# A change to a kernel

A Trainium2 kernel in raw Bass. Each change is traced through the code before it is run; then its result is given, and at the end why.

## The inputs

The reference program's inputs, by name, type and shape:

~~~text
x: float32 [16, 256, 256]
ctx_1024: float32 [16, 77, 256]
L0_xattn_Wq: float32 [256, 256]
L0_xattn_bq: float32 [256]
L0_xattn_Wkv: float32 [256, 512]
L0_xattn_bkv: float32 [512]
L0_xattn_Wp: float32 [256, 256]
L0_xattn_bp: float32 [256]
L0_ffn_ln_g: float32 [256]
L0_ffn_ln_b: float32 [256]
L0_ffn_router_w: float32 [256, 8]
L0_ffn_eg: float32 [8, 256]
L0_ffn_eb: float32 [8, 256]
L0_ffn_W1: float32 [8, 256, 1024]
L0_ffn_b1: float32 [8, 1024]
L0_ffn_W2: float32 [8, 256, 1024]
L0_ffn_b2: float32 [8, 1024]
L0_ffn_Wo: float32 [8, 1024, 256]
L0_ffn_bo: float32 [8, 256]
~~~

## The kernel

This version passes the check below. Parts that the changes do not touch are left out, as marked.

~~~python
from contextlib import ExitStack
import numpy as np
import concourse.bass as bass
from concourse import mybir
from concourse.alu_op_type import AluOpType as ALU
F32 = mybir.dt.float32
F32R = mybir.dt.float32r
BF16 = mybir.dt.bfloat16
I32 = mybir.dt.int32
U32 = mybir.dt.uint32
ACTF = mybir.ActivationFunctionType
AXX = mybir.AxisListType.X
P = 128
BATCH, SEQ, D = 16, 256, 256
CTX = 77
HEADS, HD = 16, 16
# ... lines 17 to 20 left out
TOKENS = BATCH * SEQ
NT = TOKENS // P
PAIRS = NT // 2
DC = D // P
HC = HIDDEN // P
HPC = HEADS // DC
HPB = HPC // 2
HALF = HPB * HD
# ... lines 29 to 96 left out
    after = j + 2 if kinds[0:2] == "HQ" else j + 1
# ... lines 98 to 151 left out
PR, ZR = 4, 5
MV = 4
SCALE = 1.0 / float(np.sqrt(HD))
FIRST_ROUND, OVERLAP = -5, NT
LAST_ROUND = NT + 8
LATE_GATES = PAIRS - 3
SCORES_OF_BATCH = 8
KEY_PIECES = 3 * HPC
def misc_turns():
    order = []
    for i in range(FIRST_ROUND, LAST_ROUND + 1):
        even, nb = i % 2 == 0, i // 2 + 1
        batch = 0 <= nb < BATCH
        uses = [("attn", i - 2)] if 0 <= i - 2 < NT else []
        uses += [("k", nb // 2)] if batch and even and nb % 2 == 0 else []
        uses += [("v", nb)] if batch and even else []
        uses += [("q", nb)] if batch and not even else []
        uses += [("logits", i - 5)] if 0 <= i - 5 < NT else []
        uses += [("proj", i - 2)] if 0 <= i - 2 < NT else []
        uses += [("place", i // 2 - 4)] if even and 0 <= i // 2 - 4 < PAIRS else []
        uses += [("xn", i + 3)] if 0 <= i + 3 < NT else []
        uses += [("xf", i - 4)] if 0 <= i - 4 < NT else []
        uses += [("rows", 0), ("rows", 1)] if i == NT - 2 else []
        order += [(i, u) for u in uses]
    turns, last, side = {}, [None, None], 0
    for i, u in order:
        side = 1 if i >= OVERLAP + LAG else 1 - side
        turns[u] = (side, last[side])
        last[side] = u
    return turns, last
def build(nc, a, out):
    with ExitStack() as ctx:
        scope = [ctx]
        def sb(name, shape, dt=F32):
            return scope[-1].enter_context(nc.sbuf_tensor(name, shape, dt))
        def sem(name):
            return ctx.enter_context(nc.semaphore(name))
        def sems(name, n):
            return [sem(f"{name}{i}") for i in range(n)]
        z_rows = nc.dram_tensor("z_rows", [EXPERTS * CAP, ZW], F32, kind="Internal").ap()
        v_flat = nc.dram_tensor("v_flat", [BATCH, KEYS, VW], F32, kind="Internal").ap()
        f_const, f_bv, f_rows, f_wk, f_wv, f_wq, f_wp, f_router = (
            sem(n) for n in ("f_const", "f_bv", "f_rows", "f_wk", "f_wv", "f_wq", "f_wp",
                             "f_router"))
        f_x, f_ctx = sems("f_x", XR), sems("f_ctx", 2)
        f_kblocks, f_vstore, f_vload = (sems(n, 2) for n in ("f_kblocks", "f_vstore", "f_vload"))
        f_x1, f_put = sems("f_x1_", 3), sems("f_put", ZR)
        f_dump, f_pad, f_scatter = sem("f_dump"), sem("f_pad"), sem("f_scatter")
        f_raw, f_whole = sems("f_raw", 3), sems("f_whole", 2)
        f_par, f_zg = sems("f_par", PR), sems("f_zg", 2)
        (bq_ready, setup_ready, half_ready, zeros_ready, ones_ready, mv_ready, blocks_ready) = (
            sem(n) for n in ("bq_ready", "setup_ready", "half_ready", "zeros_ready",
                             "ones_ready", "mv_ready", "blocks_ready"))
        (x_summed, x_var, xn_made, xb_made, x1_made, x1_summed, x1_var, y_made,
         xf_part, xf_made, xf_summed, xf_var, z_made, rstd_step, rstd_made) = (
# ... lines 207 to 215 stand in the diff
            sem(n) for n in ("k_out", "k_high", "xn_t_out", "q_out", "q_high",
                             "exp_made", "probs_t_out", "attn_t_out", "xf_t_out", "logits_out"))
        (k_mm, v_mm, xn_t_mm, q_mm, scores_mm, probs_t_mm, values_mm, attn_t_mm, proj_mm,
         xf_t_mm, logits_mm, place_mm) = (
            sem(n) for n in ("k_mm", "v_mm", "xn_t_mm", "q_mm", "scores_mm",
                             "probs_t_mm", "values_mm", "attn_t_mm", "proj_mm", "xf_t_mm",
                             "logits_mm", "place_mm"))
        (picked, chosen_made, both_made, cum_made, gap_made, gap_exp, gate_sum_made, g1_made,
         g2_made, marked, place_read, slot_made, totals_out, table_step, early_known, pads_known,
         full_known, half_known, quarter_known) = (
            sem(n) for n in ("picked", "chosen_made", "both_made", "cum_made", "gap_made",
                             "gap_exp", "gate_sum_made", "g1_made", "g2_made", "marked",
                             "place_read", "slot_made", "totals_out", "table_step",
                             "early_known", "pads_known", "full_known", "half_known",
                             "quarter_known"))
        (w_high, w_low, rows_t_mm, rows_scaled, rows_high, rows_low, gate_mm, up_mm, down_mm,
         gate_out, gate_clipped, silu_made, hid_made, hid_clipped, hid_high, hid_low, y_added,
         y_clipped, y_scaled, last_mm, last_added, last_clipped, first_found, part_gates, gate_known, token_kept) = (
            sem(n) for n in ("w_high", "w_low", "rows_t_mm", "rows_scaled", "rows_high",
                             "rows_low", "gate_mm", "up_mm", "down_mm", "gate_out",
                             "gate_clipped", "silu_made", "hid_made", "hid_clipped", "hid_high",
                             "hid_low", "y_added", "y_clipped", "y_scaled", "last_mm", "last_added", "last_clipped",
                             "first_found",
                             "part_gates", "gate_known", "token_kept"))
        banks = [ctx.enter_context(nc.psum_tensor(f"bank{i}", [P, 512], F32)) for i in range(8)]
        const = sb("const", [P, C_END])
        ident = const[:, C_IDENT:C_IDENT + P]
        iota = const[:, C_IOTA:C_IOTA + P]
        half = sb("half", [P, 3])
        no_sums = sb("no_sums", [1, EXPERTS])
        silu_loaded = sb("silu_loaded", [P, 1])
        count1 = sb("count1", [1, EXPERTS])
        count2 = sb("count2", [1, EXPERTS])
        over = sb("over", [1, EXPERTS, 16])
        (n_full1, end1, start1, taken1, halves, rest, pairs, end2, start2, taken2, left, end3,
         start3, row0, quarters, odd, end4, start4, taken4, last_row) = (
             sb(n, [1, EXPERTS]) for n in (
             "n_full1", "end1", "start1", "taken1", "halves", "rest", "pairs", "end2", "start2",
             "taken2", "left", "end3", "start3", "row0", "quarters", "odd", "end4", "start4",
             "taken4", "last_row"))
        begun = sb("begun", [1, MAX_HALF, EXPERTS])
        ended = sb("ended", [1, MAX_HALF, EXPERTS])
        row_in = sb("row_in", [1, MAX_HALF, EXPERTS])
        expert_f = sb("expert_f", [1, MAX_HALF])
        tables = {}
        for name, n in (("early", N_EARLY), ("full", N_LATE), ("half", MAX_HALF),
                        ("quarter", N_QUARTER)):
            tables[name] = (sb(f"{name}_expert", [1, n], I32), sb(f"{name}_row", [1, n], I32))
        tile_count = sb("tile_count", [1, 1], I32)
        pad_at = sb("pad_at", [1, EXPERTS], I32)
        par = [sb(f"par{i}", [P, X_END]) for i in range(PR)]
        bo_row = [sb(f"bo_row{i}", [P, D]) for i in range(PR)]
        is_first = sb("is_first", [P, 2, 4])
        gate = [sb(f"gate{i}", [P, 4]) for i in range(4)]
        token = [sb(f"token{i}", [P, 4], I32) for i in range(4)]
# ... lines 271 to 287 left out
        xn_t = [sb(f"xn_t{i}", [P, DC, SEQ]) for i in range(2)]
        q_t = sb("q_t", [P, DC, SEQ])
# ... lines 290 to 292 left out
        k_lo = [part[0][:, 2, :, :].rearrange("p c n -> p (c n)")[
            :, 0:DC * 2 * HPB * CTX].rearrange("p (m g h k) -> p m g h k", m=DC, g=2, h=HPB)
                for part in (wh, wl)]
        q_parts = [sb(f"q_parts{i}", [P, DC, 2, SEQ], F32R) for i in range(2)]
# ... lines 297 to 315 left out
        z = [sb(f"z{i}", [P, 2, ZW]) for i in range(ZR)]
# ... lines 317 to 332 left out
        both = sb("both", [P, NT, EXPERTS], BF16)
# ... lines 334 to 352 left out
        misc_read = {"attn": lambda i: (attn_t_out, i + 1),
                     "q": lambda b: (q_out, 2 * b + 2), "proj": lambda i: (x1_made, i + 1),
                     "xn": lambda i: (xn_t_out, i + 1), "logits": lambda i: (logits_out, i + 1),
                     "k": lambda b: (k_out, 2 * b + 2), "v": lambda b: (v_added, b + 1),
# ... lines 357 to 376 left out
        def puts(s, upto):
            return 64 * ((upto - s + ZR - 1) // ZR)
# ... lines 379 to 392 left out
        def sync_program(e):
# ... lines 394 to 403 left out
            def spread_keys(b):
                e.wait_ge(k_low, b // 2 + 1)
# ... lines 406 to 409 left out
                for h in range(HPC):
                    g, j = divmod(h, HPB)
                    part = slice(h * HD, (h + 1) * HD)
                    other = slice((1 - g) * HALF + j * HD, (1 - g) * HALF + (j + 1) * HD)
                    for rows_of, dst, w in ((part, k_hi, 0), (other, k_hi, 0), (part, k_lo, 1)):
                        e.dma_start(dst[b % 2][rows_of, :, g, j, :].bitcast(F32),
                                    k_parts[part, w, :, b % 2, :].bitcast(F32)).then_inc(
                                        f_kblocks[b % 2], 16)
            def store_values(b):
                e.wait_ge(v_added, b + 1)
                e.dma_start(v_flat[b].rearrange("(h k) d -> k h d", h=HEADS),
                            v_sb[b % 2][:, :, :]).then_inc(f_vstore[b % 2], 16)
            def load_values(b):
                e.wait_ge(f_vstore[b % 2], 16 * (b // 2 + 1))
                if b >= 2:
                    e.wait_ge(v_spread, 6 * (b - 1))
# ... lines 426 to 517 left out
            def wait_puts(upto):
                for s, fl in enumerate(f_put):
                    e.wait_ge(fl, puts(s, upto))
# ... lines 521 to 589 left out
                    e.wait_ge(fl, 16 * N_QUARTER)
                for s, fl in enumerate(f_par):
                    e.wait_ge(fl, 32 * ((tiles - s + PR - 1) // PR))
                for s, fl in enumerate(f_zg):
                    e.wait_ge(fl, 16 * ((tiles - s + 1) // 2))
                e.wait_ge(f_scatter, 16 * SUB0[tiles])
            for j in range(2, 4):
                tile(j)
            e.wait_ge(half_known, 1)
            count = e.value_load(tile_count[0:1, 0:1], min_val=MIN_TILES, max_val=MAX_TILES)
            tiles_from(e, 4, count, tile, ending)
        def pool_program(e):
            steps, kept = [0], [0]
            def stepped(instruction):
                steps[0] += 1
                instruction.then_inc(rstd_step, 1)
                e.wait_ge(rstd_step, steps[0])
            def make_xf(i):
                e.wait_ge(y_made, i + 1)
                if i == 0:
                    e.wait_ge(f_rows, 32)
                if i >= XFR:
                    e.wait_ge(xf_t_mm, i - XFR + 1)
                    e.wait_ge(z_made, i - XFR + 1)
                e.tensor_tensor(xf[i % XFR][:, :], y[i % 2][:, :], g_row, ALU.mult).then_inc(
                    xf_part, 1)
                e.wait_ge(xf_part, i + 1)
                e.tensor_tensor(xf[i % XFR][:, :], xf[i % XFR][:, :], b_row, ALU.add).then_inc(
                    xf_made, 1)
            def roots(r):
                q = r % MV
                if 0 <= r + 5 < NT:
                    e.wait_ge(x_var, r + 6)
                if 0 <= r - 2 < NT:
                    e.wait_ge(x1_var, r - 1)
                if 0 <= r - 4 < NT:
                    e.wait_ge(xf_var, r - 3)
                stepped(e.tensor_tensor(root[:, :], mv[:, q, :, 1], const[:, C_ADD:C_ADD + 3],
                                        ALU.add))
                stepped(e.tensor_tensor(root[:, :], root[:, :], half[:, :], ALU.pow))
                late = r - MV
                if 0 <= late + 5 < NT:
                    e.wait_ge(xn_made, late + 6)
                if 0 <= late - 2 < NT:
                    e.wait_ge(y_made, late - 1)
                if 0 <= late - 4 < NT:
                    e.wait_ge(z_made, late - 3)
                stepped(e.tensor_tensor(
                    scale[:, q, :, :], root[:, :].unsqueeze(1).broadcast_to([P, 2, 3]),
                    const[:, C_SIGN:C_SIGN + 6].rearrange("p (s k) -> p s k", s=2), ALU.mult))
                e.tensor_tensor(shift[:, q, :], mv[:, q, :, 0], scale[:, q, 1, :],
                                ALU.mult).then_inc(rstd_made, 1)
            def add_bp(i):
                if i == 0:
                    e.wait_ge(f_wp, 32)
# ... lines 645 to 650 stand in the diff
                    e.wait_ge(values_mm, 2 * b - 2)
                vm = const[:, C_VMASK:C_VMASK + KB * BLOCK_HEADS].rearrange(
                    "p (i j) -> p i j", i=KB)
                for j in range(BLOCK_HEADS):
                    for parts, lo, hi in ((P, 0, KB - 1), (TAIL, KB - 1, KB)):
                        e.tensor_tensor(
                            v_blocks[b % 2][0:parts, lo:hi, j, :], v_rep[b % 2][0:parts, lo:hi, :],
                            vm[0:parts, lo:hi, j:j + 1].broadcast_to([parts, hi - lo, VW]),
                            ALU.mult).then_inc(v_spread, 1)
            def put_rows(p):
                e.wait_ge(slot_made, p + 1)
                e.wait_ge(g2_made, min(p, LATE_GATES) + 1)
                e.wait_ge(marked, 2 * p + 2)
                e.wait_ge(z_made, 2 * p + 2)
                for t in range(2):
                    for k in range(2):
                        e.indirect_dma_start(
                            out=z_rows, out_offset=bass.IndirectOffsetOnAxis(
                                ap=slot[:, 2 * p + t, k:k + 1], axis=0),
                            in_=z[p % ZR][:, t, :], in_offset=None,
                            bounds_check=EXPERTS * CAP - 1, oob_is_err=True).then_inc(
                                f_put[p % ZR], 16)
            for i in range(2):
                for blocks in (k_hi, k_lo):
                    e.memset(blocks[i][:, :, :, :, :].bitcast(F32), 0.0).then_inc(blocks_ready, 1)
            e.memset(half[:, :], -0.5).then_inc(half_ready, 1)
            e.memset(zeros[:, :], 0.0).then_inc(zeros_ready, 1)
            for i in range(2):
                e.memset(v_sb[i][:, :, HD:VW], 1.0).then_inc(ones_ready, 1)
            e.memset(mv[:, :, :, :], 1.0).then_inc(mv_ready, 1)
            e.wait_ge(half_ready, 1)
            e.wait_ge(mv_ready, 1)
            e.wait_ge(f_const, 32)
            def keep(j):
                n, info = SUBS[j], zg[j % 2]
                e.wait_ge(f_zg[j % 2], 16 * (j // 2 + 1))
                e.wait_ge(f_par[j % PR], 32 * (j // PR + 1))
                if j >= 4:
                    e.wait_ge(f_scatter, 16 * SUB0[j - 3])
                    e.wait_ge(y_scaled, SUB0[j - 3])
                e.tensor_copy(token[j % 4][:, 0:n], info[:, 0:n, Z_TOKEN].bitcast(I32)).then_inc(
                    token_kept, 1)
                if j:
                    e.wait_ge(gate_known, j)
                e.tensor_scalar(is_first[:, 0, 0:n], info[:, 0:n, Z_FIRST],
                                par[j % PR][:, X_E:X_E + 1], None, ALU.is_equal).then_inc(
                                    first_found, 1)
                e.tensor_scalar(is_first[:, 1, 0:n], info[:, 0:n, Z_FIRST],
                                par[j % PR][:, X_E:X_E + 1], 1.0, ALU.is_equal,
                                ALU.subtract).then_inc(first_found, 1)
                e.wait_ge(first_found, 2 * j + 2)
                for k, col in enumerate((Z_G1, Z_G2)):
                    e.tensor_tensor(is_first[:, k, 0:n], is_first[:, k, 0:n], info[:, 0:n, col],
                                    ALU.mult).then_inc(part_gates, 1)
                e.wait_ge(part_gates, 2 * j + 2)
                e.tensor_tensor(gate[j % 4][:, 0:n], is_first[:, 0, 0:n], is_first[:, 1, 0:n],
                                ALU.subtract).then_inc(gate_known, 1)
            def scatter(j):
                if j == 0:
                    e.wait_ge(f_dump, 16 * (ROW_HALF // P))
                    for s, fl in enumerate(f_x1):
                        e.wait_ge(fl, 16 * ((NT - s + 2) // 3))
                e.wait_ge(token_kept, j + 1)
                for s in range(SUBS[j]):
                    e.wait_ge(y_scaled, SUB0[j] + s + 1)
                    if j and s == 0:
                        e.wait_ge(f_scatter, 16 * SUB0[j])
                    e.indirect_dma_start(
                        out=out, out_offset=bass.IndirectOffsetOnAxis(
                            ap=token[j % 4][:, s:s + 1], axis=0),
                        in_=yo[j % 2][:, s, :], in_offset=None, bounds_check=ROWS - 1,
                        oob_is_err=True, compute_op=ALU.add).then_inc(f_scatter, 16)
            for i in range(FIRST_ROUND, LAST_ROUND + 1):
                if 0 <= i - 3 < NT:
                    make_xf(i - 3)
                if i % 2 and 0 <= i // 2 + 1 < BATCH:
                    spread_values(i // 2 + 1)
                if i <= NT + 3:
# ... lines 729 to 734 stand in the diff
                if i == NT + 4:
                    put_rows(LATE_GATES - 2)
                    put_rows(LATE_GATES - 1)
                    keep(0)
            for p in range(LATE_GATES, PAIRS):
                put_rows(p)
            def tile(j, more=True):
                if more:
                    keep(j + 1)
                if j:
                    scatter(j - 1)
            def ending(tiles):
                scatter(tiles - 1)
            for j in range(2):
                tile(j)
            e.wait_ge(half_known, 1)
            count = e.value_load(tile_count[0:1, 0:1], min_val=MIN_TILES, max_val=MAX_TILES)
            tiles_from(e, 2, count, tile, ending)
        def act_program(e):
            def keys(t):
                ps = misc_of("k", t)
                e.wait_ge(k_mm, t + 1)
                if t:
                    e.wait_ge(k_low, t)
                    for fl in f_kblocks:
                        e.wait_ge(fl, 16 * KEY_PIECES * t)
                else:
                    e.wait_ge(f_const, 32)
                for m in range(DC):
                    e.activation(k_t[:, m, :, :].rearrange("p s k -> p (s k)"),
                                 ps[:, 2 * m * CTX:2 * (m + 1) * CTX], ACTF.Identity,
                                 bias=qk_bias[:, DC + m:DC + m + 1]).then_inc(k_out, 1)
                e.wait_ge(k_out, 2 * t + 2)
                e.activation(k_parts[:, 0, :, :, :], k_t[:, :, :, :], ACTF.Copy).then_inc(k_high, 1)
            def xn_t_copy(i):
                b, s = divmod(i, 2)
                e.wait_ge(xn_t_mm, i + 1)
                if b >= 2:
                    e.wait_ge(q_mm, b - 1)
                e.activation(xn_t[b % 2][:, :, s * P:(s + 1) * P],
                             misc_of("xn", i)[:, 0:DC * P].rearrange("p (c k) -> p c k", c=DC),
                             ACTF.Copy).then_inc(xn_t_out, 1)
            def queries(b):
                ps = misc_of("q", b)
# ... lines 779 to 784 stand in the diff
                    e.activation(q_t[:, m, :], ps[:, m * SEQ:(m + 1) * SEQ], ACTF.Identity,
                                 bias=bq_scaled[:, m:m + 1], scale=SCALE).then_inc(q_out, 1)
                e.wait_ge(q_out, 2 * b + 2)
                if b >= 2:
                    e.wait_ge(scores_mm, SCORES_OF_BATCH * (b - 1))
                for g in range(2):
                    part = slice(g * HALF, (g + 1) * HALF)
                    e.activation(q_parts[b % 2][part, :, g, :], q_t[part, :, :],
                                 ACTF.Copy).then_inc(q_high, 1)
            def exp_scores(i, m):
                e.wait_ge(less_max, 4 * i + 2 * m + 2)
                part = probs[i % 2][:, m * HPC:(m + 1) * HPC, :]
                e.activation(part, part, ACTF.Exp).then_inc(exp_made, 1)
            def probs_t_copy(i, g):
                ps = trans_bank[(3 * i + g) % 2]
                e.wait_ge(probs_t_mm, 3 * i + g + 1)
                if i >= 2 and g == 0:
                    e.wait_ge(values_mm, i - 1)
                k0 = 4 * g
                if g < 2:
                    e.activation(probs_t[i % 2][:, k0:k0 + 4, :],
                                 ps[:, :].rearrange("p (j k) -> p j k", k=P),
                                 ACTF.Copy).then_inc(probs_t_out, 1)
                else:
                    e.activation(probs_t[i % 2][:, k0, :], ps[:, 0:P], ACTF.Copy)
                    e.activation(probs_t[i % 2][0:TAIL, k0 + 1, :], ps[0:TAIL, P:2 * P],
                                 ACTF.Copy).then_inc(probs_t_out, 1)
            def attn_t_copy(i):
                e.wait_ge(attn_t_mm, i + 1)
                if i >= 2:
                    e.wait_ge(proj_mm, i - 1)
                e.activation(attn_t[i % 2][:, :, :],
                             misc_of("attn", i)[:, 0:DC * P].rearrange("p (c k) -> p c k", c=DC),
                             ACTF.Copy).then_inc(attn_t_out, 1)
            def xf_t_copy(i):
                e.wait_ge(xf_t_mm, i + 1)
                if i >= 2:
                    e.wait_ge(logits_mm, i - 1)
                e.activation(xf_t[i % 2][:, :, :],
                             misc_of("xf", i)[:, 0:DC * P].rearrange("p (c k) -> p c k", c=DC),
                             ACTF.Copy).then_inc(xf_t_out, 1)
            def logits_copy(i):
                e.wait_ge(logits_mm, i + 1)
                if i >= 2:
                    e.wait_ge(best_index, i - 1)
                e.activation(logits[i % 2][:, :], misc_of("logits", i)[:, 0:EXPERTS],
                             ACTF.Copy).then_inc(logits_out, 1)
            def make_xn(i):
                r, q = rstd_of(0, i)
                e.wait_ge(rstd_made, r + 6)
                if i >= 2:
                    e.wait_ge(xn_t_mm, i - 1)
                e.activation(xn[i % 2][:, :], xs[i % XR][:, :], ACTF.Identity,
                             bias=shift[:, q, 0:1], scale=scale[:, q, 0, 0:1]).then_inc(xn_made, 1)
            def make_y(i):
# ... lines 840 to 845 left out
            def make_z(i):
# ... lines 847 to 849 left out
                if p >= ZR and t == 0:
                    e.wait_ge(f_put[p % ZR], puts(p % ZR, p - ZR + 1))
                e.activation(z[p % ZR][:, t, 0:D], xf[i % XFR][:, :], ACTF.Identity,
                             bias=shift[:, q, 2:3], scale=scale[:, q, 0, 2:3]).then_inc(z_made, 1)
            def mark(p):
                e.wait_ge(picked, p + 1)
                if p >= ZR:
                    e.wait_ge(f_put[p % ZR], puts(p % ZR, p - ZR + 1))
                e.activation(z[p % ZR][:, :, Z_TOKEN].bitcast(I32),
                             const[:, C_TOKEN + 2 * p:C_TOKEN + 2 * p + 2], ACTF.Copy).then_inc(
                                 marked, 1)
                e.activation(z[p % ZR][:, :, Z_FIRST], pick[p % 2][:, :, 0], ACTF.Copy).then_inc(
                    marked, 1)
            def gate_exp(p0, p1):
                e.wait_ge(gap_made, p1)
                part = gates[:, 2 * p0:2 * p1]
                e.activation(part, part, ACTF.Exp).then_inc(gap_exp, 1)
# ... lines 867 to 982 left out
            def drain_rest(i):
# ... lines 984 to 989 left out
                if i % 2 == 0 and p < PAIRS:
                    if p < LATE_GATES:
                        gate_exp(p, p + 1)
                    if p == PAIRS - 1:
                        gate_exp(LATE_GATES, PAIRS)
                    if p in (LATE_GATES - 1, PAIRS - 1):
# ... lines 996 to 1048 left out
            for j in range(2):
                tile(j)
            e.wait_ge(half_known, 1)
            count = e.value_load(tile_count[0:1, 0:1], min_val=MIN_TILES, max_val=MAX_TILES)
            tiles_from(e, 2, count, tile, ending)
        def dve_program(e):
            steps = [0]
            def stepped(instruction):
                steps[0] += 1
                instruction.then_inc(table_step, 1)
                e.wait_ge(table_step, steps[0])
            def softmax_input(i, m):
                if m == 0 and i >= 2:
                    e.wait_ge(probs_t_mm, 3 * (i - 1))
                u0 = 4 * i + 2 * m
                for g in range(2):
                    u = u0 + g
                    hs = slice(m * HPC + g * HPB, m * HPC + (g + 1) * HPB)
                    view = score_bank[u % 3][:, 0:HPB * CTX].rearrange("p (h k) -> p h k", h=HPB)
                    e.wait_ge(scores_mm, u + 1)
                    e.tensor_reduce(maxes[i % 2][:, hs], view, AXX, ALU.max).then_inc(max_found, 1)
                for g in range(2):
                    u = u0 + g
                    hs = slice(m * HPC + g * HPB, m * HPC + (g + 1) * HPB)
                    view = score_bank[u % 3][:, 0:HPB * CTX].rearrange("p (h k) -> p h k", h=HPB)
                    e.wait_ge(max_found, u + 1)
                    e.tensor_tensor(probs[i % 2][:, hs, :], view,
                                    maxes[i % 2][:, hs].unsqueeze(2).broadcast_to([P, HPB, CTX]),
                                    ALU.subtract).then_inc(less_max, 1)
            def low_keys(t):
                e.wait_ge(k_high, t + 1)
                e.tensor_tensor(k_parts[:, 1, :, :, :], k_t[:, :, :, :],
                                k_parts[:, 0, :, :, :].bitcast(F32), ALU.subtract).then_inc(
                                    k_low, 1)
            def mv_free(r):
                if r - MV >= FIRST_ROUND:
                    e.wait_ge(rstd_made, r - MV + 6)
            def xf_sums(i):
                e.wait_ge(xf_made, i + 1)
                e.bn_stats(stats[:, 2, i % MV, :], xf[i % XFR][:, :]).then_inc(xf_summed, 1)
            def xf_variance(i):
                r, q = rstd_of(2, i)
                e.wait_ge(xf_summed, i + 1)
                mv_free(r)
                e.bn_aggr(mv[:, q, 2, :], stats[:, 2, i % MV, :]).then_inc(xf_var, 1)
            def make_x1(i):
                e.wait_ge(proj_mm, i + 1)
                e.wait_ge(xb_made, i + 1)
                if i >= 3:
                    e.wait_ge(f_x1[i % 3], 16 * (i // 3))
                    e.wait_ge(y_made, i - 2)
                e.tensor_tensor(x1[i % 3][:, :], misc_of("proj", i)[:, 0:D], xs[i % XR][:, :],
                                ALU.add).then_inc(x1_made, 1)
            def low_queries(b):
                for g in range(2):
# ... lines 1104 to 1111 stand in the diff
                e.bn_stats(stats[:, 1, i % MV, :], x1[i % 3][:, :]).then_inc(x1_summed, 1)
            def x1_variance(i):
                r, q = rstd_of(1, i)
                e.wait_ge(x1_summed, i + 1)
                mv_free(r)
                e.bn_aggr(mv[:, q, 1, :], stats[:, 1, i % MV, :]).then_inc(x1_var, 1)
            def x_sums(i):
                e.wait_ge(f_x[i % XR], 16 * (i // XR + 1))
                e.bn_stats(stats[:, 0, i % MV, :], xs[i % XR][:, :]).then_inc(x_summed, 1)
            def x_variance(i):
                r, q = rstd_of(0, i)
                e.wait_ge(x_summed, i + 1)
                mv_free(r)
                e.bn_aggr(mv[:, q, 0, :], stats[:, 0, i % MV, :]).then_inc(x_var, 1)
            def normalized(i):
                view = value_bank[:, 0:HEADS * VW].rearrange("p (h d) -> p h d", h=HEADS)
                e.wait_ge(values_mm, i + 1)
                e.reciprocal(recip[i % 2][:, :].unsqueeze(2), view[:, :, HD:VW]).then_inc(
                    recip_made, 1)
                e.wait_ge(recip_made, i + 1)
                if i >= 2:
                    e.wait_ge(attn_t_mm, i - 1)
                e.tensor_tensor(attn[i % 2][:, :].rearrange("p (h d) -> p h d", h=HEADS),
                                view[:, :, 0:HD],
                                recip[i % 2][:, :].unsqueeze(2).broadcast_to([P, HEADS, HD]),
                                ALU.mult).then_inc(attn_made, 1)
            def best_experts(i):
                p, t = divmod(i, 2)
                e.wait_ge(logits_out, i + 1)
                e.max(best[:, i, :], logits[i % 2][:, :]).then_inc(best_made, 1)
                e.wait_ge(best_made, i + 1)
                if t == 0 and p >= 2:
                    e.wait_ge(picked, p - 1)
                e.max_index(best_idx[p % 2][:, t, :], best[:, i, :], logits[i % 2][:, :]).then_inc(
                    best_index, 1)
            def add_value_bias(b):
                e.wait_ge(v_mm, b + 1)
                if b == 0:
                    e.wait_ge(f_bv, 16)
                    e.wait_ge(ones_ready, 2)
                if b >= 2:
                    e.wait_ge(f_vstore[b % 2], 16 * (b // 2))
                e.tensor_tensor(v_sb[b % 2][:, :, 0:HD],
                                misc_of("v", b)[0:CTX, 0:D].rearrange("k (h d) -> k h d", h=HEADS),
                                bv_row[0:CTX, :].rearrange("k (h d) -> k h d", h=HEADS),
                                ALU.add).then_inc(v_added, 1)
            def route(p):
                t0 = slice(2 * p, 2 * p + 2)
                if p >= 2:
                    e.wait_ge(marked, 2 * p - 2)
                e.wait_ge(best_index, 2 * p + 2)
                e.tensor_copy(pick[p % 2][:, :, :], best_idx[p % 2][:, :, 0:2]).then_inc(picked, 1)
                e.tensor_tensor(gates[:, t0], best[:, t0, 1], best[:, t0, 0],
                                ALU.subtract).then_inc(gap_made, 1)
                e.wait_ge(picked, p + 1)
# ... lines 1167 to 1198 left out
            def gate_norm(p0, p1):
                e.wait_ge(gap_exp, min(p0, LATE_GATES) + 1)
                for p in range(p0, p1):
                    if p >= ZR:
                        e.wait_ge(f_put[p % ZR], puts(p % ZR, p - ZR + 1))
                e.tensor_scalar(gate_sum[:, 2 * p0:2 * p1], gates[:, 2 * p0:2 * p1], 1.0, None,
                                ALU.add).then_inc(gate_sum_made, 1)
                e.wait_ge(gate_sum_made, min(p0, LATE_GATES) + 1)
                for p in range(p0, p1):
                    e.reciprocal(z[p % ZR][:, :, Z_G1], gate_sum[:, 2 * p:2 * p + 2]).then_inc(
                        g1_made, 1)
                for p in range(p0, p1):
                    e.wait_ge(g1_made, p + 1)
                    mul = e.tensor_tensor(z[p % ZR][:, :, Z_G2], gates[:, 2 * p:2 * p + 2],
                                          z[p % ZR][:, :, Z_G1], ALU.mult)
                mul.then_inc(g2_made, 1)
            def span(dst_n, dst_end, dst_start):
                stepped(e.tensor_tensor_scan(dst_end[:, :], dst_n[:, :], no_sums[:, :], 0.0, ALU.add,
                                             ALU.add))
                stepped(e.tensor_tensor(dst_start[:, :], dst_end[:, :], dst_n[:, :], ALU.subtract))
# ... lines 1219 to 1224 left out
            def spread_slots(n, end, start):
# ... lines 1226 to 1231 left out
                stepped(e.tensor_tensor(begun[:, 0:n, :], begun[:, 0:n, :], ended[:, 0:n, :],
                                        ALU.subtract))
# ... lines 1234 to 1264 left out
            def count_halves():
# ... lines 1266 to 1269 left out
                stepped(e.scalar_tensor_tensor(odd[:, :], halves[:, :], float(ROW_HALF),
                                               count2[:, :], ALU.mult, ALU.subtract))
                stepped(e.tensor_scalar(odd[:, :], odd[:, :], float(P), None, ALU.is_ge))
                stepped(e.scalar_tensor_tensor(quarters[:, :], halves[:, :], 2.0, odd[:, :],
                                               ALU.mult, ALU.subtract))
# ... lines 1275 to 1277 left out
                stepped(e.tensor_tensor(halves[:, :], halves[:, :], taken4[:, :], ALU.subtract))
# ... lines 1279 to 1282 left out
            def full_table():
                spread_slots(N_LATE, end2, start2)
                taken_by(taken2, N_LATE)
                stepped(e.tensor_tensor(row0[:, :], taken1[:, :], start2[:, :], ALU.subtract))
# ... lines 1287 to 1289 left out
            def half_table():
# ... lines 1291 to 1297 left out
                stepped(e.scalar_tensor_tensor(row0[:, :], taken2[:, :], 2.0, start3[:, :], ALU.mult,
                                               ALU.subtract))
# ... lines 1300 to 1322 left out
            def round_ops(i):
# ... lines 1324 to 1334 left out
                if not even and 0 <= p < PAIRS:
                    if p < LATE_GATES:
                        gate_norm(p, p + 1)
                    elif p == PAIRS - 1:
                        gate_norm(LATE_GATES, PAIRS)
# ... lines 1340 to 1376 left out
            def low_weights(j, w, c, more=True):
# ... lines 1378 to 1381 left out
                e.tensor_tensor(wl[q][:, w, c, :], raw[w][:, c, :], wh[q][:, w, c, :].bitcast(F32),
                                ALU.subtract).then_inc(w_low, 1)
            def low_rows(j):
# ... lines 1385 to 1388 left out
                e.tensor_tensor(xl[j % 2][:, :, 0:n], xa[:, :, 0:n],
                                xh[j % 2][:, :, 0:n].bitcast(F32), ALU.subtract).then_inc(
# ... lines 1391 to 1417 left out
            def low_hidden(n):
# ... lines 1419 to 1421 left out
                e.tensor_tensor(hl[n % (HR - 1)][:, :], hid[n % 3][:, :],
                                hh[n % HR][:, :].bitcast(F32), ALU.subtract).then_inc(hid_low, 1)
            def finish_tile(j):
                n = SUBS[j]
                e.wait_ge(down_mm, UNIT0[j + 1])
                if j == 1:
                    for s, fl in enumerate(f_put):
                        e.wait_ge(fl, puts(s, PAIRS))
# ... lines 1430 to 1453 left out
                at_low = rows_at(j)[3]
                for u in range(UNITS[j]):
                    n = UNIT0[j] + u
                    if more and u == at_low:
                        low_rows(j + 1)
                    if u:
                        for piece in splits(j, u - 1, more):
                            low_weights(*piece, more)
                    elif j:
                        for piece in splits(j - 1, UNITS[j - 1] - 1):
                            low_weights(*piece)
                    late(n, UNIT0[j + 1])
                    if not more and u == CLOSE_AT:
                        finish_tile(j - 1)
                        clip_out(j - 1)
                    clip_gate(n)
                    if more and u == LAG - 1 and j:
                        finish_tile(j - 1)
                    if outputs_after(j, u) is not None:
                        clip_out(outputs_after(j, u))
                    if j == 0:
                        round_ops(OVERLAP + u)
                        if u == UNITS[0] - 1:
                            count_halves()
                    if j == 1 and u == 0:
                        full_table()
                    if j == 1 and u == 2:
                        half_table()
                    if j == 2 and u == 2:
                        quarter_table()
            def ending(tiles):
                j = tiles - 1
                late(UNIT0[tiles], UNIT0[tiles])
                late(UNIT0[tiles] + 1, UNIT0[tiles])
                e.wait_ge(f_scatter, 16 * SUB0[j - 1])
                for s in range(SUBS[j]):
                    rows = yo[j % 2][:, s, :]
                    e.wait_ge(last_mm, s + 1)
                    e.tensor_tensor(rows, last_bank(j, s)[:, 0:D], bo_row[j % PR][:, :],
                                    ALU.add).then_inc(last_added, 1)
                    e.wait_ge(last_added, s + 1)
                    e.tensor_scalar(rows, rows, CLIP_OUT, -CLIP_OUT, ALU.min, ALU.max).then_inc(
                        last_clipped, 1)
            for j in range(2):
                tile(j)
            count = e.value_load(tile_count[0:1, 0:1], min_val=MIN_TILES, max_val=MAX_TILES)
            tiles_from(e, 2, count, tile, ending)
        def pe_program(e):
            def claim(name, i):
                bank, before = misc[name, i]
                if before:
                    e.wait_ge(*misc_read[before[0]](before[1]))
                return misc_bank[bank]
            def scores(i, m):
                b, s = divmod(i, 2)
# ... lines 1509 to 1514 stand in the diff
                        e.wait_ge(less_max, u0 + g - 2)
                    for k, ks in enumerate((k_hi, k_lo)):
                        mm = e.matmul(score_bank[(u0 + g) % 3][:, 0:HPB * CTX],
                                      q_parts[b % 2][:, m, g, s * P:(s + 1) * P],
                                      ks[b % 2][:, m, g, :, :].rearrange("p h k -> p (h k)"),
                                      start=(k == 0), stop=(k == 1))
                    mm.then_inc(scores_mm, 1)
            def transpose_probs(i, g):
                v = 3 * i + g
                ps = trans_bank[v % 2]
                flat = probs[i % 2][:, :, :].rearrange("p h k -> p (h k)")
                if g == 0:
                    e.wait_ge(exp_made, 2 * i + 2)
                if v >= 2:
                    e.wait_ge(probs_t_out, v - 1)
                for j, k in enumerate(range(4 * g, min(4 * g + 4, KB))):
                    size = P if k < KB - 1 else TAIL
                    mm = e.transpose(ps[0:size, j * P:(j + 1) * P], flat[:, k * P:k * P + size],
                                     ident)
                mm.then_inc(probs_t_mm, 1)
            def transpose_attn(i):
                ps = claim("attn", i)
                e.wait_ge(attn_made, i + 1)
                for c in range(DC):
                    mm = e.transpose(ps[:, c * P:(c + 1) * P], attn[i % 2][:, c * P:(c + 1) * P],
                                     ident)
                mm.then_inc(attn_t_mm, 1)
            def queries(b):
                ps = claim("q", b)
                e.wait_ge(xn_t_out, 2 * b + 2)
                if b == 0:
                    e.wait_ge(f_wq, 16)
                for m in range(DC):
                    for c in range(DC):
                        mm = e.matmul(ps[:, m * SEQ:(m + 1) * SEQ], wq[:, c, m * P:(m + 1) * P],
                                      xn_t[b % 2][:, c, :], start=(c == 0), stop=(c == DC - 1))
                mm.then_inc(q_mm, 1)
            def project(i):
                ps = claim("proj", i)
                e.wait_ge(attn_t_out, i + 1)
                if i == 0:
                    e.wait_ge(f_wp, 32)
                for c in range(DC):
                    mm = e.matmul(ps[:, 0:D], attn_t[i % 2][:, c, :], wp[:, c, :], start=(c == 0),
                                  stop=(c == DC - 1))
                mm.then_inc(proj_mm, 1)
            def transpose_xn(i):
                ps = claim("xn", i)
                e.wait_ge(xn_made, i + 1)
                for c in range(DC):
                    mm = e.transpose(ps[:, c * P:(c + 1) * P], xn[i % 2][:, c * P:(c + 1) * P],
                                     ident)
                mm.then_inc(xn_t_mm, 1)
            def twice(at, moving):
                size, n = moving.shape
# ... lines 1570 to 1574 left out
            def values(i):
                b = i // 2
                if i:
                    e.wait_ge(attn_made, i)
                if i % 2 == 0:
                    e.wait_ge(v_spread, 6 * (b + 1))
# ... lines 1581 to 1671 left out
            def round_second(i):
                if NT - 2 <= i < NT:
                    e.wait_ge(less_max, 4 * i)
# ... lines 1675 to 1692 left out
            def transpose_rows(j, cols):
                e.wait_ge(f_zg[j % 2], 16 * (j // 2 + 1))
                for c in cols:
                    if j == 0:
                        claim("rows", c)
                    elif j == 1:
                        e.wait_ge(less_max, 4 * NT)
# ... lines 1700 to 1710 left out
            def up(n, w, ps, free, done):
                j, u = UNIT_OF[n]
                cols = WIDTH if TYPES[j] == "F" else ROW_HALF
                if n == 0:
                    e.wait_ge(less_max, 4 * NT)
# ... lines 1716 to 1747 left out
            def down(n, more=True):
                j, u = UNIT_OF[n]
                q = split_before(j) % 2
                if u == 0:
                    if j:
                        e.wait_ge(y_added, YBANK0[j])
                    else:
                        e.wait_ge(attn_made, NT)
# ... lines 1756 to 1810 left out
            e.wait_ge(less_max, 4 * NT - 2)
# ... lines 1812 to 1852 left out
def kernel(**inputs):
# ... lines 1854 to 1898 left out
    return r.results[0]["out_rows"][0:TOKENS].reshape(BATCH, SEQ, D)
~~~

## The check

Each version is built for the chip and then run in the instruction-level simulator with its race detector on. The run must end, and the outputs must be finite and agree with the reference within bounds. A version can fail by a data race, a semaphore race, a deadlock, NaN or inf, wrong values, a read of memory that it has not written, or a refusal by the build. The simulator fills memory that was never written with NaN and refuses most reads of bytes that still belong to an earlier tile. The race detector takes semaphore waits and drains, with what follows from them, as order. Queue order serves between TensorE's matmuls and transposes, except in the row-tile case below; on another engine it does not order a compute instruction's write after an earlier compute instruction's read, whatever the distance. It also counts as data races, when nothing orders them, two engines on one PSUM bank and 32-partition quadrant, reads included; two matmuls from different row tiles of one tiling mode into one bank and quadrant; and two Pool instructions in which different Q7 cores both read or both write the same 16 partitions, the cores being counted from each operand's start partition. A wait on an engine's compute instruction covers its earlier compute instructions. Most reads of SBUF or PSUM bytes last written under another tensor's name are refused, padding included.

## Change 1, to the kernel above

~~~diff
--- before.py
+++ after.py
@@ -207,9 +207,9 @@
             sem(n) for n in ("x_summed", "x_var", "xn_made", "xb_made", "x1_made",
                              "x1_summed", "x1_var", "y_made", "xf_part", "xf_made",
                              "xf_summed", "xf_var", "z_made", "rstd_step", "rstd_made"))
-        (k_low, q_low, v_added, v_spread, max_found, less_max, recip_made, attn_made, best_made,
+        (k_low, q_low, q_late, v_added, v_spread, max_found, less_max, recip_made, attn_made, best_made,
          best_index) = (
-            sem(n) for n in ("k_low", "q_low", "v_added", "v_spread", "max_found", "less_max",
+            sem(n) for n in ("k_low", "q_low", "q_late", "v_added", "v_spread", "max_found", "less_max",
                              "recip_made", "attn_made", "best_made", "best_index"))
         (k_out, k_high, xn_t_out, q_out, q_high, exp_made, probs_t_out, attn_t_out,
          xf_t_out, logits_out) = (
@@ -645,6 +645,16 @@
                 e.wait_ge(xn_made, i + 1)
                 e.tensor_tensor(xs[i % XR][:, :], xs[i % XR][:, :], bp_row, ALU.add).then_inc(
                     xb_made, 1)
+            def late_queries(b):
+                e.wait_ge(xb_made, 2 * b + 1)
+                for g in range(2):
+                    part = slice(g * HALF, (g + 1) * HALF)
+                    other = slice((1 - g) * HALF, (2 - g) * HALF)
+                    e.wait_ge(q_high, 2 * b + g + 1)
+                    e.tensor_tensor(q_parts[b % 2][other, :, g, P:SEQ], q_t[part, :, P:SEQ],
+                                    q_parts[b % 2][part, :, g, P:SEQ].bitcast(F32),
+                                    ALU.subtract).then_inc(q_late, 1)
+                    e.wait_ge(q_late, 2 * b + g + 1)
             def spread_values(b):
                 e.wait_ge(f_vload[b % 2], 32 * (b // 2 + 1))
                 if b >= 2:
@@ -729,6 +739,8 @@
                     roots(i)
                 if 0 <= i < NT:
                     add_bp(i)
+                if 0 <= i < NT and i % 2 == 0:
+                    late_queries(i // 2)
                 p = i // 2 - 5
                 if i % 2 == 0 and 0 <= p < LATE_GATES - 2:
                     put_rows(p)
@@ -779,6 +791,7 @@
                 e.wait_ge(q_mm, b + 1)
                 if b:
                     e.wait_ge(q_low, 2 * b)
+                    e.wait_ge(q_late, 2 * b)
                 else:
                     e.wait_ge(bq_ready, 1)
                 for m in range(DC):
@@ -1104,8 +1117,8 @@
                     part = slice(g * HALF, (g + 1) * HALF)
                     other = slice((1 - g) * HALF, (2 - g) * HALF)
                     e.wait_ge(q_high, 2 * b + g + 1)
-                    e.tensor_tensor(q_parts[b % 2][other, :, g, :], q_t[part, :, :],
-                                    q_parts[b % 2][part, :, g, :].bitcast(F32),
+                    e.tensor_tensor(q_parts[b % 2][other, :, g, 0:P], q_t[part, :, 0:P],
+                                    q_parts[b % 2][part, :, g, 0:P].bitcast(F32),
                                     ALU.subtract).then_inc(q_low, 1)
             def x1_sums(i):
                 e.wait_ge(x1_made, i + 1)
@@ -1509,6 +1522,8 @@
                 if s == 0 and m == 0:
                     e.wait_ge(q_low, 2 * b + 2)
                     e.wait_ge(f_kblocks[b % 2], 16 * KEY_PIECES * (b // 2 + 1))
+                if s == 1 and m == 0:
+                    e.wait_ge(q_late, 2 * b + 2)
                 u0 = 4 * i + 2 * m
                 for g in range(2):
                     if u0 + g >= 3:
~~~

### Trace

1. The hunks, in order.
- Hunk 1 declares one more semaphore, `q_late`.
- Hunk 2 adds Pool `late_queries(b)`: waits on `xb_made`, `q_high` and `q_late`, reads `q_t[part, :, P:SEQ]` and `q_parts[b % 2][part, :, g, P:SEQ]`, writes `q_parts[b % 2][other, :, g, P:SEQ]`, increments `q_late`.
- Hunk 3 calls it in even rounds i with b = i // 2, after `add_bp(i)`.
- Hunk 4 makes ScalarE `queries(b)` wait `q_late >= 2b` for b > 0.
- Hunk 5 narrows VectorE `low_queries` to columns `0:P`.
- Hunk 6 makes TensorE `scores(i, m)` wait `q_late >= 2b + 2` when s == 1 and m == 0.

2. Shapes. HPC = 8, HPB = 4, HALF = 64, DC = 2, SEQ = 256, NT = 32. For g = 0, part = 0:64 and other = 64:128. For g = 1, part = 64:128 and other = 0:64. Each operand is [64, 2, 128]. VectorE covers columns 0:128 and Pool 128:256, so the low halves are still written in full, by the same subtraction. No SBUF is added. About 130 semaphores are printed, short of the 256 on the core, of which some are reserved.

3. Semaphore counts. Even rounds 0 to 30 give b = 0 to 15, two increments each. b = 0 takes `q_late` to 1, then 2; b = 7 to 15, 16; b = 15 to 31, 32. TensorE waits for 2 at tile 1, 16 at tile 15, 32 at tile 31. ScalarE waits for 2 at b = 1 and 30 at b = 15. Pool alone increments `q_late` and waits after each increment, so each value has one source. `add_bp(i)` raises `xb_made` to i + 1, and i = 2b gives exactly the awaited `2 * b + 1`. `q_high` reaches 2b + g + 1 from ScalarE's copy for g. All targets are reachable and unambiguous.

4. Reads of `q_t` and the high part. ScalarE writes `q_t` (`q_out`), waits `q_out >= 2b + 2`, then writes `q_parts[b % 2][part, :, g, :]` with `.then_inc(q_high, 1)`. Pool's `e.wait_ge(q_high, 2 * b + g + 1)` follows both, so the bytes are written, under the same names, before the first read. Can the next batch overwrite the single `q_t` while Pool reads it? The new `e.wait_ge(q_late, 2 * b)` in `queries(b)` stands before the writes and covers both of batch b - 1's Pool instructions.

5. Pool's write against earlier matmul reads. `q_parts[0]` is reused at b = 2, after tiles 0 and 1 read it. ScalarE waits `scores_mm >= 8 * (b - 1)` = 8 before its copies; tile i's scores end at 4i + 4, so 8 covers tiles 0 and 1. Pool waits on `q_high`, which follows from that wait. At b = 15 the value is 112, the end of tile 27, batch 13. The chain holds on every trip.

6. Matmul reads of the late columns. `q_parts[b % 2][:, m, g, s * P:(s + 1) * P]` touches columns 128:256 only for s = 1. The wait `q_late >= 2b + 2` precedes the matmuls at m = 0. The calling lines are left out. The existing `q_low` wait at `s == 0 and m == 0` and u0 = 4i + 2m point to m = 0 being issued first, and the Trainium skill, "TensorE: Matmul & The Clock Gate", states that matmuls start and end in program order. Tile s = 0 needs only `q_low`, which still covers its columns.

7. VectorE beside Pool. Both read `q_t`, in different columns of SBUF. Their writes go to the same partitions and g but disjoint columns. Nothing overlaps.

8. A cycle of waits? By `misc_turns`, ("q", nb) with nb = i // 2 + 1 falls in odd round 2b - 1, so Pool in round 2b waits for work of the round before. ScalarE `queries(b + 1)` in round 2b + 1 waits for Pool's round 2b. ("attn", i - 2) puts tile 2b + 1's attention in round 2b + 3. The round of `scores` is in lines left out. Pool's earlier work in round 2b is `make_xf(2b - 3)`, `roots(2b)` and `add_bp(2b)`, which need tiles 2b - 3 and 2b - 2 past attention and `xn_made`. None of those printed waits needs the scores of tile 2b + 1. No cycle appears in the printed lines.

9. Pool neighbours and Q7 cores. The check counts two unordered Pool instructions in which different cores both read or both write the same 16 partitions, cores counted from each operand's start partition. In `late_queries`, g = 1 starts at partition 64, so core 0 reads partitions 64 to 79, which core 4 handles in a 128-partition instruction. Before the first instruction stands `e.wait_ge(xb_made, 2 * b + 1)`, on `add_bp`, which covers all earlier Pool instructions, `roots(i)` included. Between g = 0 and g = 1, and after g = 1, stands `e.wait_ge(q_late, 2 * b + g + 1)`. The next Pool instruction, for instance `put_rows` or the next round's `make_xf`, starts after that wait. Both sides are fenced.

10. Operand legality on Pool. All three operands are SBUF. Both inputs start on the same partition (0 or 64), which is what the Trainium skill, "VectorE: DVE Perf Modes", says the compiler compares for `tensor_tensor`; the output start is not part of that comparison. The output starts 64 partitions away from the inputs. The Trainium skill, "GPSIMD Engine Reference", says that in ordinary elementwise work each core keeps to its own 16 partitions, and that warning counts against this instruction. The check's own wording, cores counted from each operand's start partition, describes operands of one Pool instruction that start at different partitions, which supports it. The output is a float32r view written from Pool without `.bitcast(F32)`; the printed Pool memsets of `k_hi` and `k_lo` use the bitcast. Whether Pool may write float32r, and whether the build refuses the shifted output, the Trainium skill does not say. This stays an open risk, not a shown fault.

11. Values. Pool computes `q_t` minus the high part in fp32. The result is a small residual, so any difference in rounding to float32r affects only the low-order correction of the scores for odd tiles.

12. Weighing. No race, count mismatch, cycle or unwritten read follows from the printed lines. The riskiest new access is Pool's read of the single `q_t` buffer against ScalarE's next write, closed by `e.wait_ge(q_late, 2 * b)`. The Q7 hazard is closed by the `xb_made` and `q_late` waits. The remaining doubt is step 10, a refusal at build of the float32r output or the shifted partitions on Pool, which would come before anything else but rests on no stated rule. The forecast is a pass, with a build refusal as the likeliest alternative.

Verdict before the run: it passes the check (chance of passing: 62 in 100).

### Result

The version failed with a data race.

~~~text
RaceCondition: Serialization hazard (Pool instruction with Q7 core 4 reading SBUF partitions 64-79 then Pool instruction with Q7 core 0 reading SBUF partitions 64-79): the earlier instruction completes at semaphore $129 >= 64 and engine Pool has only waited for $129 >= 0 when the current instruction issues; two Q7 cores both reading, or both writing, the same 16 SBUF partitions at the same time can corrupt data and hang the Pool engine (seen on trn2 hardware). Make the Pool engine wait for the earlier instruction's completion before it issues the current one.
Earlier instruction:
I-2840 :  PL DMACopy out=[dt.float32@z_rows_set:[[260, 34816], [1, 260]]] in=[dt.float32@z0_set+260:[[520, 128], [1, 260]], dt.int32@slot_set+3:[[64, 128], [1, 1]], R[Pool_val_34815_2838]] queue=qPoolDynamic mode=Copy oob_is_err=True cce_op=AluOpType.bypass single_packet=False ant_dge_precooked=False  update:S[f_put0]+=16
Current instruction:
I-2896 :  PL TensorTensor wait:S[q_high]>=14 out=[dt.float32r@q_parts0_set+384:[[1024, 64], [512, 2], [1, 128]]] in=[dt.float32@q_t_set+32896:[[512, 64], [256, 2], [1, 128]], dt.float32@q_parts0_set+65920:[[1024, 64], [512, 2], [1, 128]]] op=AluOpType.subtract  update:S[q_late]++1
~~~

## Trying a fix

I-2840 is the last DMA of `put_rows(0)`: `z0` with t = 1, slot column 3, bringing `f_put0`, $129, to 64. Pool issues it in round 10, after `late_queries(5)`. I-2896 waits `q_high` >= 14, so it is `late_queries(6)`, g = 1, in round 12. Its inputs start at partition 64, where core 0 reads 64-79; core 4 reads them for the DMA. `e.wait_ge(xb_made, 2 * b + 1)` fences compute instructions, but a DMA completes on its own semaphore, and Pool has waited for none. The change's new slice `q_t[part, :, P:SEQ]` on Pool sets this off. Every batch from 6 to 15 needs the previous `put_rows(b - 6)` complete. One wait at the head of `late_queries` supplies that and leaves `put_rows` free to run on until then.

~~~diff
--- before.py
+++ after.py
@@ -648,4 +648,6 @@
             def late_queries(b):
                 e.wait_ge(xb_made, 2 * b + 1)
+                if b >= 6:
+                    e.wait_ge(f_put[(b - 6) % ZR], puts((b - 6) % ZR, b - 5))
                 for g in range(2):
                     part = slice(g * HALF, (g + 1) * HALF)
~~~

For p = b - 6, `puts(p % ZR, p + 1)` is 64 at batches 6 to 10 and 128 at 11 to 15: exactly the increments issued on that semaphore. Later ones follow the wait in Pool's program, so no count is ambiguous. Earlier rounds have waited for the older puts. The DMAs are already issued and need nothing more from Pool, so no deadlock follows. The remaining risk is a fault in batches or phases after this message, or a Pool DMA in a left-out line. Chance of passing: 87 in 100.

The patched version passed the check.

The run confirms that waiting for `put_rows(b - 6)` closes the overlap in every batch; the patched version was not run on a chip. The patch cures the fault and keeps the whole change, giving up only the freedom of those DMAs to stay in flight into the next `late_queries`. "Pool has waited for none" is too wide: Pool waits on `f_const` and `f_vload`; what it lacked was a wait on `f_put`. No other printed place needs mending.

## Why change 1 failed

The deciding rule is in the check's description: two Q7 cores must not both read the same 16 partitions unordered, the cores being counted from each operand's start partition. The Trainium skill, "DMA: Bandwidth & Descriptors", makes a DMA's own semaphore the sign of completion. Before the change no printed Pool compute instruction after `put_rows` started away from partition 0, so the cores matched. The message says that such overlap can corrupt data and hang Pool on trn2.

The trace in hindsight. Step 9 went wrong. It said that the wait on `xb_made` "covers all earlier Pool instructions" and closed with "Both sides are fenced." It looked at `put_rows` only as the instruction that follows `late_queries`, never as one still in flight two rounds later.

No printed Pool line of change 1 waits on `f_put`, although `put_rows` increments it by 16 per DMA. Following round 10 into round 12 would have set the DMA, reading on 128 partitions, against the g = 1 read from partition 64. Step 8's list of Pool's work in round 2b served its question about a cycle of waits; it was no search for DMAs left from earlier rounds. Step 12 repeated the false closure. Step 2's "About 130 semaphores" is low: the printed names make 138 besides the XR of `f_x`.

Step 10's doubt is settled for the build: the patched version keeps the float32r output and the shifted partitions. That shows nothing about the chip. Step 10 was also wrong to count each core's own 16 partitions against the shifted output, as that takes the cores as fixed to partitions, while they are counted from the operand's start partition.

To carry over. When a Pool instruction is added, list every earlier Pool instruction that may still be in flight, DMAs and earlier rounds included, and whose reads or writes touch the same 16 partitions through another core, as counted from each operand's start partition. For each, find a wait or an explicit drain that puts its completion before the new instruction; for a DMA, a wait on its own semaphore, by Pool or through a chain of waits, gives that order. A wait on a later Pool compute instruction did not cover it in this check.
